# Eight-batch block of attention, gated MLPs and state-space scan with split weights

A Trainium2 kernel in raw Bass, and a series of changes to it. Each change is traced through the code, then its result is given.

The kernel runs eight batches through a software pipeline in which stages W, X, Y and Z of successive batches interleave in the order of `SCHED`. The sync engine loads each weight, float32 or int32, into a shared staging area inside `decay`, the scalar engine forms its fp16 high part and increments `w_hi`, and the vector engine forms its fp16 low part and increments `w_lo`. From `dn0` on these steps are placed at fixed points of `SCHED` by `HIGH_TURN` and `LOW_TURN`, and `EXACT_TURN` places sums of squares that show whether four low parts are all zero. The tensor engine multiplies the halves into eight PSUM banks, four for X and W and four for Y and Z. Semaphores order everything: `w_in`, `w_hi` and `w_lo` for the weights, `full` for the banks and one per intermediate result.

## The inputs

The reference program's inputs, by name, type and shape:

~~~text
L0_attn_x: float32 [8, 512, 256]
L0_attn_Wq: float32 [256, 256]
L0_attn_Wk: float32 [256, 256]
L0_attn_Wv: float32 [256, 256]
L0_attn_Wo: float32 [256, 256]
L0_ffn_wq_gate: int32 [704, 256]
L0_ffn_s_gate: float32 [704]
L0_ffn_wq_up: int32 [704, 256]
L0_ffn_s_up: float32 [704]
L0_ffn_wq_down: int32 [256, 704]
L0_ffn_s_down: float32 [256]
L1_attn_ln_w: float32 [256]
L1_attn_ln_b: float32 [256]
L1_attn_W_in: float32 [256, 1288]
L1_attn_dt_bias: float32 [8]
L1_attn_A_log: float32 [8]
L1_attn_D: float32 [8]
L1_attn_norm_w: float32 [512]
L1_attn_W_out: float32 [512, 256]
L1_attn_fc1_w: float32 [256, 1024]
L1_attn_fc1_b: float32 [1024]
L1_attn_fc2_w: float32 [1024, 256]
L1_attn_fc2_b: float32 [256]
L1_ffn_gate_w: float32 [704, 256]
L1_ffn_up_w: float32 [704, 256]
L1_ffn_down_w: float32 [256, 704]
L1_ffn_gate_s: float32 [704]
L1_ffn_up_s: float32 [704]
L1_ffn_down_s: float32 [256]
~~~

## The kernel

This version passes the check below. Parts that the changes do not touch are left out, as marked.

~~~python
from contextlib import ExitStack
import numpy as np
import concourse.bass as bass
from concourse import mybir
ALU = mybir.AluOpType
ACT = mybir.ActivationFunctionType
F32 = mybir.dt.float32
F16 = mybir.dt.float16
I32 = mybir.dt.int32
P = 128
NB, S, D = 8, 512, 256
KD = D // P
NT = S // P
HID = 704
NPAIR = HID // P
NMIX = NPAIR
NUP = 2 * NPAIR + 1
HALF = P // 2
DI, DXB, NH, HD = 512, 128, 8, 64
NG = 2
GH = NH // NG
INTER = 1024
KI = DI // P
KF = INTER // P
CZ, CX, CDT, CC = 0, DI, DI + 2 * DXB, DI + 2 * DXB + NH
NSMALL = 2 * DXB + NH
WIN = CC + DI
EPS = 1e-5
WS = 64.0
ZERO_POINT = 128.0
DECAY_FLOOR = -110.0
MASKED = -30000.0
SSM_DENOM = float(D) ** 0.5 / S
def at(b, per, k):
    return b * per + k
def plan(names, first):
    count, uses = [0] * 4, {}
    for i, name in enumerate(names):
        uses[name] = (first + i % 4, count[i % 4])
        count[i % 4] += 1
    return uses, {first + j: count[j] for j in range(4)}
QKV_USES = [f"{w}{m}" for m in range(KD) for w in "kvq"]
X_USES = ([f"o{i}" for i in range(NT // 2)] + [f"tr{m}" for m in range(KD)] + [f"up{t}" for t in range(NUP)]
          + [f"dn{i}" for i in range(NT // 2)] + QKV_USES + [f"hs{m}" for m in range(KD)])
SCHED = [("Z", "down"), ("Y", "gate"), ("Y", "proj"), ("X", "out"), ("Y", "decays"), ("Y", "seg", 0), ("Y", "seg", 1),
         ("X", "res"), ("Y", "seg", 2), ("Y", "seg", 3), ("Y", "fc1"), ("X", "tr"), ("Y", "fc2"), ("Y", "pairs", 0), ("Y", "pairs", 1),
         ("X", "up", 0, 3), ("Y", "chunk", 0), ("X", "up", 3, 4), ("Y", "pairs", 2), ("X", "up", 4, 5),
         ("Y", "turned", 0), ("Y", "chunk", 1), ("X", "up", 5, 6), ("Y", "pairs", 3), ("X", "up", 6, 8),
         ("Y", "turned", 1), ("Y", "chunk", 2), ("X", "up", 8, 11), ("Y", "turned", 2), ("Y", "chunk", 3),
         ("X", "down"), ("W", "split"), ("X", "sum", 0), ("X", "sum", 1), ("Y", "turned", 3), ("Y", "out"),
         ("W", "qkv", 0), ("W", "vh", 0), ("Y", "norm"), ("X", "hat"), ("W", "qkv", 1), ("Y", "tr"), ("X", "tr2"),
         ("W", "vh", 1), ("Y", "up", 0, 11),
         ("X", "hs"), ("X", "x2")]
EXACT = ("up0", "dn0", "up1", "dn1")
EXACT_TURN = {("X", "up", 0, 3): "up0", ("X", "up", 5, 6): "dn0", ("X", "down"): "up1", ("X", "sum", 1): "dn1",
              ("X", "tr2"): None}
HIGH_TURN = {("Y", "proj"): "dn0", ("X", "out"): "win", ("X", "res"): "fc1", ("X", "up", 3, 4): "wout",
             ("X", "up", 4, 5): "up1", ("X", "up", 6, 8): "fc2", ("X", "up", 8, 11): "dn1"}
LOW_TURN = {("Y", "proj"): "dn0", ("X", "res"): "win", ("X", "up", 0, 3): "fc1", ("X", "up", 4, 5): "wout",
            ("X", "up", 5, 6): "up1", ("X", "up", 8, 11): "fc2", ("X", "down"): "dn1"}
LAST_X = SCHED[:SCHED.index(("X", "up", 8, 11))] + [
    ("X", "up", 8, 9), ("Y", "turned", 2), ("Y", "chunk", 3), ("X", "up", 9, 11), ("Y", "turned", 3), ("Y", "out"),
    ("X", "down"), ("Y", "norm"), ("Y", "tr"), ("X", "sum", 0), ("Y", "up", 0, 2), ("X", "sum", 1), ("Y", "up", 2, 6),
    ("X", "hat"), ("Y", "up", 6, 11), ("X", "tr2"), ("X", "hs"), ("X", "x2")]
Y_PARTS = {"down": lambda: [f"dn{i}" for i in range(NT // 2)],
           "proj": lambda: [f"sm{i}" for i in range(NT)] + ["bt"] + [f"ct{j}" for j in range(GH)],
           "gate": lambda: [f"z{i}" for i in range(NT)], "decays": lambda: ["cum"],
           "seg": lambda c: [f"seg{c}_{g}" for g in range(NG)], "pairs": lambda c: [f"g{c}_{g}" for g in range(NG)],
           "chunk": lambda c: [f"yi{c}"] + ([f"yx{c}"] if c else []) + ([f"ds{c}"] if c < NT - 1 else []),
           "turned": lambda c: [f"ty{c}"], "fc1": lambda: [f"f{t}" for t in range(KF)],
           "fc2": lambda: [f"m{i}" for i in range(NT // 2)], "out": lambda: [f"o{i}" for i in range(NT // 2)],
           "norm": lambda: [],
           "tr": lambda: [f"tq{m}" for m in range(KD)], "up": lambda a, e: [f"up{t}" for t in range(a, e)]}
Y_USES = []
for ch, kind, *arg in [s for s in SCHED if s[0] == "Y"] + [s for s in SCHED if s[0] == "Z"]:
    Y_USES += Y_PARTS[kind](*arg)
XU, XN = plan(X_USES, 0)
QKV_COUNT = {k: sum(XU[u][0] == k for u in QKV_USES) for k in range(4)}
YU, YN = plan(Y_USES, 4)
USES = {"X": (XU, XN), "Y": (YU, YN)}
WEIGHTS = [
    ("wqkv", KD, 3 * D, False, WS), ("wo", KD, D, False, WS), ("up0", KD, NUP * P, True, 1.0),
    ("dn0", NPAIR + 1, D, True, 1.0), ("win", KD, WIN, False, WS), ("fc1", KD, INTER, False, WS),
    ("wout", KI, D, False, WS), ("up1", KD, NUP * P, False, 1.0), ("fc2", KF, D, False, WS),
    ("dn1", NPAIR + 1, D, False, 1.0)]
WIDX = {w[0]: i for i, w in enumerate(WEIGHTS)}
WIDE = ("up0", "win", "up1")
STAGE = max(k * c for n, k, c, _, _ in WEIGHTS if n in WIDE)
def same_stage_before(i):
    users = [j for j in range(i) if (WEIGHTS[j][0] in WIDE) == (WEIGHTS[i][0] in WIDE)]
    return users[-1] + 1 if users else 0
COLS = {"lnw": KD, "lnb": KD, "fc1b": KF, "normw": KI, "sup0": NUP, "sup1": NUP}
ROWS = {"dtb": NH, "alog": NH, "dskip": NH, "sdn0": D, "sdn1": D, "fc2b": D}
def starts(sizes):
    ends = np.cumsum([0] + list(sizes.values())).tolist()
    return dict(zip(sizes, ends))
def build(nc, ins, out):
    with ExitStack() as ctx:
        def sb(name, shape, dt=F32):
            return ctx.enter_context(nc.sbuf_tensor(name, shape, dt))
        def sem(name):
            return ctx.enter_context(nc.semaphore(name))
        bank = [ctx.enter_context(nc.psum_tensor(f"bank{i}", [P, 512], F32)) for i in range(8)]
        full = [sem(f"full{i}") for i in range(8)]
        hi = {n: sb(f"{n}_hi", [P, k, c], F16) for n, k, c, _, _ in WEIGHTS}
        lo = {n: sb(f"{n}_lo", [P, k, c], F16) for n, k, c, _, _ in WEIGHTS}
        decay = sb("decay", [P, (NT + 1) * NH * P])
        def stage(n, k, c):
            return decay[:, 0:k * c] if n in WIDE else decay[:, STAGE:STAGE + k * c]
        cols, rows = sb("cols", [P, sum(COLS.values())]), sb("rows", [P, sum(ROWS.values())])
        col = {n: cols[:, c:c + COLS[n]] for n, c in starts(COLS).items()}
        row = {n: rows[:, c:c + ROWS[n]] for n, c in starts(ROWS).items()}
        ident = sb("ident", [P, P])
        allone = sb("allone", [P, P])
        upto = sb("upto", [P, P])
        after = sb("after", [P, P])
        upto16, after16 = sb("upto16", [P, P], F16), sb("after16", [P, P], F16)
        negid = sb("negid", [P, P], F16)
        past = sb("past", [P, GH, P], F16)
        spare = sb("spare", [P, 1])
        rest = sb("rest", [P, len(EXACT)])
        all_exact = sb("all_exact", [1, 1], I32)
        half = sb("half", [P, NT])
        eps, ws2_di, ws2_eps = sb("eps", [P, NT]), sb("ws2_di", [P, NT]), sb("ws2_eps", [P, NT])
# ... lines 125 to 146 left out
        E = decay[:, 0:NT * NH * P].rearrange("p (c h t) -> p c h t", c=NT, h=NH)
# ... lines 148 to 157 left out
        ygh, ygl = sb("ygh", [P, KI, S], F16), sb("ygl", [P, KI, S], F16)
        wide_h, wide_l = sb("wide_h", [P, KF, S], F16), sb("wide_l", [P, KF, S], F16)
        glh, gll = wide_h, wide_l
        F = {}
        for ch in "XY":
            F[ch] = dict(
                r=sb(f"r{ch}", [P, NT, D]), xa=sb(f"xa{ch}", [P, NT, D]),
                stats=sb(f"stats{ch}", [P, NT, 6]), mv=sb(f"mv{ch}", [P, NT, 2]),
                ve=sb(f"ve{ch}", [P, NT]), rs=sb(f"rs{ch}", [P, NT]),
                th=xh if ch == "X" else hsh, tl=xl if ch == "X" else hsl,
                sg=sb(f"sg{ch}", [P, S]), h32=sb(f"h32{ch}", [P, 2, S]), hh=wide_h, hl=wide_l)
        gl32 = F["Y"]["h32"]
        vx, rx2, vy, hsc, twice = (sb(n, [P, NT]) for n in ("vx", "rx2", "vy", "hsc", "twice"))
        hat = F["X"]["xa"]
        yout = sb("yout", [P, NT, D])
        w_in = [sem("w_in_wide"), sem("w_in_narrow")]
        rows_in = sem("rows_in")
        w_hi, w_lo = sem("w_hi"), sem("w_lo")
        consts, masks, aneg_done, normws_done, zp_done = (
            sem(n) for n in ("consts", "masks", "aneg_done", "normws_done", "zp_done"))
        rest_done, exact_summed, exact_done = sem("rest_done"), sem("exact_summed"), sem("exact_done")
        xt_in, xn_in, stored = sem("xt_in"), sem("xn_in"), sem("stored")
        xh_done, xl_done, k_done, kv_done, cum_done, vh_done, vhh_done, vhl_done = (
            sem(n) for n in ("xh_done", "xl_done", "k_done", "kv_done", "cum_done", "vh_done", "vhh_done", "vhl_done"))
        C = {ch: {n: sem(f"{n}_{ch}") for n in (
            "part", "r", "stats", "mv", "ve", "rs", "xa", "th", "tl", "sg", "h", "hh", "hl")} for ch in "XY"}
        (rx2_done, vx_done, vxe_done, vy_done, hsc_done, twice_done, hat_done, x2_done, x2b_done, hs_done, hsh_done,
         hsl_done, bT_done, cT_done, xbn_done, dtz_done, z_done, absz_done, e_done, u_done, l_done, dt_step, dt_done,
         dta_done, a_done, ah_done, al_done, decs_done, Rh_done, Rl_done, E_done, W_done, xdt_done, xw_done, st_step, st_done, dx_done, yi_done,
         yb_done, y_done, yg_done, ss_done, rms_step, rms_done, ygh_done, ygl_done, gl_done, glh_done, gll_done,
         m_done, yhalf_done, yout_done) = (sem(n) for n in (
# ... lines 189 to 193 left out
        RN = {"X": NT, "Y": NT}
# ... lines 195 to 221 left out
        def wait_before(eng, signal, b, per, k):
            if not isinstance(b, int) or b:
                eng.wait_ge(signal, at(b, per, k - per))
        def filled(eng, ch, name, b):
            k, n = USES[ch][0][name]
            value = at(b, USES[ch][1][k], n + 1)
            if name in QKV_USES:
                value = at(b, XN[k], n + 1 - XN[k])
                if isinstance(b, int) and b == 0:
                    value = 1 + [u for u in QKV_USES if XU[u][0] == k].index(name)
            if ch == "X" and not (name in QKV_USES and isinstance(b, int) and b == 0):
                value = value + QKV_COUNT[k]
                if isinstance(b, int) and b == NB - 1 and name.startswith("hs"):
                    value -= QKV_COUNT[k]
            eng.wait_ge(full[k], value)
            return bank[k]
        def use(ch, name):
            return USES[ch][0][name][0]
# ... lines 240 to 251 left out
            def turns():
                turn(2, 1, 0, None)
                with eng.Fori(2, NB - 1) as i:
                    turn(i + 1, i, i - 1, i - 2)
                turn(None, NB - 1, NB - 2, NB - 3, LAST_X)
                turn(None, None, NB - 1, NB - 2)
                turn(None, None, None, NB - 1)
# ... lines 259 to 268 left out
        block = ctx.enter_context(nc.Block())
        @block.sync
        def _(sp):
            def load_xt(b):
                wait_before(sp, xl_done, b, 1, 1)
                sp.dma_start(xt[:], ins["xt"][bass.ds(b, 1)].rearrange("o (k p) s -> (o p) k s", p=P)).then_inc(xt_in, 16)
            def load_xn(b):
                wait_before(sp, C["X"]["r"], b, RN["X"], NT // 2)
                sp.dma_start(xn[:], ins["x"][bass.ds(b, 1)].rearrange("o (i p) d -> (o p) i d", p=P)).then_inc(xn_in, 16)
            def load_x(b):
                load_xt(b)
                load_xn(b)
            def store(b):
                sp.wait_ge(yout_done, b + 1)
                sp.dma_start(out[bass.ds(b, 1)].rearrange("o (i p) d -> (o p) i d", p=P), yout[:]).then_inc(stored, 16)
            for i, (n, k, c, integer, _) in enumerate(WEIGHTS):
                if same_stage_before(i):
                    sp.wait_ge(w_lo, same_stage_before(i))
                dst = stage(n, k, c)
                sp.dma_start(dst.bitcast(I32) if integer else dst, ins[n]).then_inc(w_in[n not in WIDE], 16)
                if n == "wqkv":
                    load_xt(0)
                if n == "wo":
                    load_xn(0)
                if n == "up0":
                    sp.dma_start(cols[:], ins["cols"]).then_inc(rows_in, 16)
                    sp.dma_start(rows[:], ins["rows"].partition_broadcast(P)).then_inc(rows_in, 16)
                if n == "win":
                    load_x(1)
            load_x(2)
            with sp.Fori(3, NB) as b:
                load_x(b)
                store(b - 3)
            for b in range(NB - 3, NB):
                store(b)
            sp.wait_ge(stored, 16 * NB + 1)
        @block.tensor
        def _(pe):
            def fill(ch, name, b):
                k, n = USES[ch][0][name]
                names = [u for u, (bank_, _) in USES[ch][0].items() if bank_ == k]
                ahead = lambda u: int(ch == "X" and u in QKV_USES)
                for back in range(1, len(names) + 1):
# ... lines 312 to 319 left out
            skipped = set()
            def three(dst, lh, ll, rh, rl, first=True, last=True, shared=False):
                passes = [(lh, rh)] + ([(lh, rl)] if rl is not None else []) + ([(ll, rh)] if ll is not None else [])
                for n, (a, c) in enumerate(passes):
                    end = nc.tensor.matmul(dst, a, c, start=first and n == 0, stop=last and n == len(passes) - 1,
                                           skip_group_check=shared)
                return end
            def low_part(w, *where):
                return None if w in skipped else lo[w][where]
            def product(dst, lh, ll, rh, rl, tiles, ready=None):
                for n, k in enumerate(tiles):
                    if ready:
                        ready(k)
                    last = three(dst, lh(k), ll(k), rh(k), rl(k), n == 0, n == len(tiles) - 1)
                return last
            def chan_tile(dst, w, c0, act_h, act_l, m=P, ready=None):
                return product(dst, lambda k: hi[w][:, k, c0:c0 + m], lambda k: low_part(w, slice(0, P), k, slice(c0, c0 + m)),
                               lambda k: act_h[:, k, :], lambda k: act_l[:, k, :], range(KD), ready)
            def tok_tile(dst, i, act_h, act_l, w, c0, n, tiles):
                return product(dst, lambda k: act_h[:, k, i * P:(i + 1) * P], lambda k: act_l[:, k, i * P:(i + 1) * P],
                               lambda k: hi[w][:, k, c0:c0 + n], lambda k: low_part(w, slice(0, P), k, slice(c0, c0 + n)),
                               tiles)
            def transposes(ch, b, names, src):
                for m in range(KD):
                    dst = fill(ch, names[m], b)
                    for i in range(NT):
                        last = nc.tensor.transpose(dst[:, i * P:(i + 1) * P], src[:, i, m * P:(m + 1) * P], ident[:])
                    last.then_inc(full[use(ch, names[m])], 1)
            def qkv(b, m):
                pe.wait_ge(xl_done, at(b, 1, 1))
                for w, c0 in (("k", D), ("v", 2 * D), ("q", 0)):
                    dst = fill("X", f"{w}{m}", b)
                    chan_tile(dst[:], "wqkv", c0 + m * P, xh, xl).then_inc(full[use("X", f"{w}{m}")], 1)
            def two_rows(dst, pair, a_h, a_l, w, k, end):
                for j in range(2):
# ... lines 355 to 367 left out
            def rows_of_two(dst, pair, a_h, a_l, w, tiles, ready):
                for k in range(tiles):
                    ready(k)
                    last = two_rows(dst, pair, a_h, a_l, w, k, k == tiles - 1)
                return last
            def attn_out(b):
                if isinstance(b, int) and b == 0:
                    pe.wait_ge(w_lo, WIDX["wo"] + 1)
                for i in range(NT // 2):
                    dst = fill("X", f"o{i}", b)
                    rows_of_two(dst, i, vhh, vhl, "wo", KD, lambda k: pe.wait_ge(vhl_done, at(b, KD, k + 1))
                                ).then_inc(full[use("X", f"o{i}")], 1)
            def x_tr(b):
                pe.wait_ge(C["X"]["xa"], at(b, 1, 1))
                transposes("X", b, ["tr0", "tr1"], F["X"]["xa"])
            def up(ch, w):
                def go(b, a, e):
                    if isinstance(b, int) and b == 0:
                        pe.wait_ge(w_lo, WIDX[w] + 1)
                    for t in range(a, e):
                        dst = fill(ch, f"up{t}", b)
                        chan_tile(dst[:], w, t * P, F[ch]["th"], F[ch]["tl"],
                                  ready=(lambda k: pe.wait_ge(C[ch]["tl"], at(b, KD, k + 1))) if t == 0 else None
                                  ).then_inc(full[use(ch, f"up{t}")], 1)
                return go
            def down(ch, w, b, i):
                if isinstance(b, int) and b == 0:
                    pe.wait_ge(w_lo, WIDX[w] + 1)
                dst = fill(ch, f"dn{i}", b)
                rows_of_two(dst, i, F[ch]["hh"], F[ch]["hl"], w, NPAIR + 1,
                            lambda k: pe.wait_ge(C[ch]["hl"], at(b, NPAIR + 1, k + 1))).then_inc(
                    full[use(ch, f"dn{i}")], 1)
            def x_down(b):
                for i in range(NT // 2):
                    down("X", "dn0", b, i)
            def z_down(b):
                if isinstance(b, int) and b == 0:
                    pe.wait_ge(w_lo, WIDX["dn1"] + 1)
                f = F["Y"]
                dst = [fill("Y", f"dn{i}", b) for i in range(NT // 2)]
# ... lines 408 to 413 left out
            def x_tr2(b):
                pe.wait_ge(hat_done, at(b, 1, 1))
                transposes("X", b, ["hs0", "hs1"], hat)
            def proj(b):
                for i in range(NT):
                    dst = fill("Y", f"sm{i}", b)
                    tok_tile(dst[:, 0:NSMALL], i, hsh, hsl, "win", CX, NSMALL, range(KD)).then_inc(
                        full[use("Y", f"sm{i}")], 1)
                dst = fill("Y", "bt", b)
                chan_tile(dst[:], "win", CX + DXB, hsh, hsl).then_inc(full[use("Y", "bt")], 1)
                for j in range(GH):
                    dst = fill("Y", f"ct{j}", b)
                    chan_tile(dst[:], "win", CC + j * P, hsh, hsl).then_inc(full[use("Y", f"ct{j}")], 1)
            def decays(b):
                dst = fill("Y", "cum", b)
# ... lines 429 to 434 left out
            def gate(b):
                if isinstance(b, int) and b == 0:
                    pe.wait_ge(w_lo, len(WEIGHTS))
                pe.wait_ge(hsl_done, at(b, KD, KD))
                for i in range(NT):
                    dst = fill("Y", f"z{i}", b)
                    tok_tile(dst[:], i, hsh, hsl, "win", CZ, DI, range(KD)).then_inc(full[use("Y", f"z{i}")], 1)
            def seg(b, c):
                for g in range(NG):
# ... lines 444 to 448 left out
                    nc.tensor.matmul(dst[:], after16[:], Rl[c % 2][:, group, :], start=False, stop=False)
                    nc.tensor.matmul(dst[:], negid[:], past[:], start=False, stop=True).then_inc(
                        full[use("Y", f"seg{c}_{g}")], 1)
            def pairs(b, c):
                tok_part = slice(c * P, (c + 1) * P)
                for g in range(NG):
# ... lines 455 to 458 left out
                    part = slice(g * HD, (g + 1) * HD)
                    nc.tensor.matmul(dst[:], bT[part, tok_part], cT[part, :, tok_part], start=True, stop=True).then_inc(
                        full[use("Y", f"g{c}_{g}")], 1)
            def chunk(b, c):
# ... lines 463 to 484 left out
            def turned(b, c):
                dst = fill("Y", f"ty{c}", b)
                pe.wait_ge(yg_done, at(b, NT, c + 1))
                for k in range(KI):
                    last = nc.tensor.transpose(dst[:, k * P:(k + 1) * P], yy[:, c % 2, k * P:(k + 1) * P], ident[:])
                last.then_inc(full[use("Y", f"ty{c}")], 1)
            def fc1(b):
                for t in range(KF):
                    dst = fill("Y", f"f{t}", b)
                    chan_tile(dst[:], "fc1", t * P, hsh, hsl).then_inc(full[use("Y", f"f{t}")], 1)
            def fc2(b):
                for i in range(NT // 2):
                    dst = fill("Y", f"m{i}", b)
                    rows_of_two(dst, i, glh, gll, "fc2", KF, lambda k: pe.wait_ge(gll_done, at(b, KF, k + 1))
                                ).then_inc(full[use("Y", f"m{i}")], 1)
            def y_out(b):
# ... lines 501 to 506 left out
            def y_tr(b):
                pe.wait_ge(C["Y"]["xa"], at(b, 1, 1))
                transposes("Y", b, ["tq0", "tq1"], F["Y"]["xa"])
            def rest_sum(name):
                if name is not None:
                    return
                pe.wait_ge(rest_done, len(EXACT))
                for n in range(len(EXACT)):
                    last = nc.tensor.matmul(bank[4][:, 0:1], allone[:], rest[:, n:n + 1], start=n == 0,
# ... lines 516 to 525 left out
                    turns()
            pe.wait_ge(masks, 7)
            pe.wait_ge(w_lo, WIDX["wqkv"] + 1)
            per_engine(pe, {
                "rest": rest_sum, "both ways": both_ways,
                ("W", "qkv"): qkv, ("X", "out"): attn_out, ("X", "tr"): x_tr, ("X", "up"): up("X", "up0"),
                ("X", "down"): x_down, ("X", "tr2"): x_tr2, ("Y", "proj"): proj, ("Y", "gate"): gate,
                ("Y", "decays"): decays, ("Y", "seg"): seg, ("Y", "pairs"): pairs, ("Y", "chunk"): chunk,
                ("Y", "turned"): turned, ("Y", "fc1"): fc1, ("Y", "fc2"): fc2, ("Y", "out"): y_out,
                ("Y", "tr"): y_tr, ("Y", "up"): up("Y", "up1"), ("Z", "down"): z_down})
        @block.scalar
        def _(act):
            def weight(name):
                i = WIDX[name]
                n, k, c, integer, scale = WEIGHTS[i]
                act.wait_ge(w_in[n not in WIDE], 16 * sum((w[0] in WIDE) == (n in WIDE) for w in WEIGHTS[:i + 1]))
                src, dst = stage(n, k, c), hi[n][:].rearrange("p k c -> p (k c)")
                if n == "wout":
                    act.wait_ge(normws_done, 1)
                    for kk in range(KI):
                        last = nc.scalar.activation(hi[n][:, kk, :], src[:, kk * c:(kk + 1) * c], ACT.Copy,
                                                    scale=normws[:, kk:kk + 1])
                elif integer:
                    act.wait_ge(zp_done, 1)
                    last = nc.scalar.activation(dst, src.bitcast(I32), ACT.Identity, bias=zero_point[:], scale=scale)
                else:
                    last = nc.scalar.activation(dst, src, ACT.Copy, scale=scale)
                last.then_inc(w_hi, 1)
            def rest_of(name):
                if name is None:
                    return
                n = EXACT.index(name)
                act.wait_ge(w_lo, WIDX[name] + 1)
                if n:
                    act.wait_ge(rest_done, n)
                flat = lo[name][:].rearrange("p k c -> p (k c)")
                scratch = zs[:].rearrange("p c d -> p (c d)").bitcast(F16)[:, 0:flat.shape[-1]]
                nc.scalar.activation(scratch, flat, ACT.Square, accum_out=rest[:, n:n + 1]).then_inc(rest_done, 1)
            def split(b):
                act.wait_ge(xt_in, at(b, 16, 16))
                nc.scalar.copy(xh[:], xt[:]).then_inc(xh_done, 1)
            def qkv(b, m):
                src = filled(act, "X", f"k{m}", b)
                nc.scalar.activation(ksb[:, m, :], src[:], ACT.Copy, scale=WS ** -2).then_inc(k_done, 1)
            def vh(b, m):
                act.wait_ge(vh_done, at(b, KD, m + 1))
                nc.scalar.copy(vhh[:, m, :], vh32[:, m, :]).then_inc(vhh_done, 1)
            def split_tr(ch, names):
                def go(b):
                    for m in range(KD):
                        src = filled(act, ch, names[m], b)
                        nc.scalar.copy(F[ch]["th"][:, m, :], src[:]).then_inc(C[ch]["th"], 1)
                return go
            def up(ch, scales):
                def go(b, a, e):
                    f = F[ch]
                    for t in range(a, e):
                        p0, p1 = (0, P) if t < 2 * NPAIR else (HALF, P)
                        pair = t // 2 if t < 2 * NPAIR else NPAIR
                        if t % 2 == 0:
                            src = filled(act, ch, f"up{t}", b)
                            if pair:
                                act.wait_ge(C[ch]["h"], at(b, NPAIR + 1, pair))
                            if t < 2 * NPAIR:
                                nc.scalar.activation(f["sg"][:], src[:], ACT.Silu,
                                                     scale=col[scales][:, t:t + 1]).then_inc(C[ch]["sg"], 1)
                            else:
                                nc.scalar.activation(f["sg"][HALF:P, :], src[0:HALF, :], ACT.Silu,
                                                     scale=col[scales][0:HALF, t:t + 1]).then_inc(C[ch]["sg"], 1)
                        if t % 2 or t == 2 * NPAIR:
                            act.wait_ge(C[ch]["h"], at(b, NPAIR + 1, pair + 1))
                            nc.scalar.copy(f["hh"][p0:P, pair, :], f["h32"][p0:P, pair % 2, :]).then_inc(C[ch]["hh"], 1)
                return go
            def x_tr2(b):
                for m in range(KD):
                    src = filled(act, "X", f"hs{m}", b)
                    nc.scalar.activation(hs32[:, m, :], src[:], ACT.Identity, bias=col["lnb"][:, m:m + 1],
                                         scale=col["lnw"][:, m:m + 1]).then_inc(hs_done, 1)
            def proj(b):
                for i in range(NT):
                    src = filled(act, "Y", f"sm{i}", b)
                    nc.scalar.activation(xbn[:, i, :], src[:, 0:2 * DXB], ACT.Copy, scale=1 / WS).then_inc(xbn_done, 1)
                act.preload_act_table_set("natural_log_exp_and_others")
                src = filled(act, "Y", "bt", b)
                nc.scalar.activation(bT[:], src[:], ACT.Copy, scale=1 / WS).then_inc(bT_done, 1)
                for j in range(GH):
                    if j == 0:
                        act.wait_ge(absz_done, at(b, 1, 1))
                        nc.scalar.activation(dte[:], dta[:], ACT.Exp, scale=-1.0).then_inc(e_done, 1)
                    if j == 1:
                        act.wait_ge(u_done, at(b, 1, 1))
                        nc.scalar.activation(dtl[:], dtu[:], ACT.Ln).then_inc(l_done, 1)
                    src = filled(act, "Y", f"ct{j}", b)
                    nc.scalar.activation(cT[:, j, :], src[:], ACT.Copy, scale=1 / WS).then_inc(cT_done, 1)
            def decays(b):
                src = filled(act, "Y", "cum", b)
                nc.scalar.activation(decs[:].rearrange("p w c h -> p (w c h)"), src[:, 0:3 * NT * NH], ACT.Exp).then_inc(
                    decs_done, 1)
            def gate(b):
                for i in range(NT):
                    src = filled(act, "Y", f"z{i}", b)
                    nc.scalar.activation(zs[:, i, :], src[:], ACT.Silu, scale=1 / WS).then_inc(z_done, 1)
            def seg(b, c):
                for g in range(NG):
                    src = filled(act, "Y", f"seg{c}_{g}", b)
                    nc.scalar.activation(E[:, c, g * GH:(g + 1) * GH, :].rearrange("p h t -> p (h t)"), src[:],
                                         ACT.Exp).then_inc(E_done, 1)
            def turned(b, c):
                act.wait_ge(yg_done, at(b, NT, c + 1))
                if c:
                    act.wait_ge(ss_done, at(b, NT, c))
                nc.scalar.activation(sq[:], yy[:, c % 2, :], ACT.Square, accum_out=ss[:, c:c + 1]).then_inc(ss_done, 1)
                src = filled(act, "Y", f"ty{c}", b)
                nc.scalar.copy(ygh[:, :, c * P:(c + 1) * P], src[:].rearrange("p (k t) -> p k t", k=KI)).then_inc(
                    ygh_done, 1)
            def fc1(b):
                for t in range(KF):
                    src = filled(act, "Y", f"f{t}", b)
                    if t >= 2:
                        act.wait_ge(gll_done, at(b, KF, t - 1))
                    nc.scalar.activation(gl32[:, t % 2, :], src[:], ACT.Gelu_apprx_tanh, bias=col["fc1b"][:, t:t + 1],
                                         scale=1 / WS).then_inc(gl_done, 1)
            weight("wqkv")
            split(0)
            weight("wo")
            act.wait_ge(rows_in, 16 * 2)
            nc.scalar.activation(aneg[:], row["alog"][:], ACT.Exp).then_inc(aneg_done, 1)
            per_engine(act, {
# ... lines 654 to 659 left out
        def _(dve):
# ... lines 661 to 665 left out
            for tile, value in ((half, -0.5), (eps, EPS), (ws2_di, WS ** 2 / DI), (ws2_eps, WS ** 2 * EPS)):
                v.memset(tile[:], value).then_inc(consts, 1)
            def weight(name):
                i = WIDX[name]
                n, k, c, integer, scale = WEIGHTS[i]
                src, high, low_ = stage(n, k, c), hi[n], lo[n]
                dve.wait_ge(w_hi, i + 1)
                if n == "wout":
                    for kk in range(KI):
                        last = v.scalar_tensor_tensor(out=low_[:, kk, :], in0=src[:, kk * c:(kk + 1) * c],
                                                      scalar=normws[:, kk:kk + 1], in1=high[:, kk, :],
                                                      op0=ALU.mult, op1=ALU.subtract)
                else:
                    last = v.scalar_tensor_tensor(out=low_[:].rearrange("p k c -> p (k c)"),
                                                  in0=src.bitcast(I32) if integer else src,
                                                  scalar=-ZERO_POINT if integer else scale,
                                                  in1=high[:].rearrange("p k c -> p (k c)"),
                                                  op0=ALU.add if integer else ALU.mult, op1=ALU.subtract)
                last.then_inc(w_lo, 1)
            def low(out, src, high):
                return v.tensor_tensor(out, src, high, ALU.subtract)
# ... lines 687 to 696 left out
            def normed(ch, out, scale, done):
                f = F[ch]
                for i in range(NT):
                    last = v.tensor_scalar(out[:, i, :], f["r"][:, i, :], f["mv"][:, i, 0:1], scale[:, i:i + 1],
                                           ALU.subtract, ALU.mult)
                last.then_inc(done, 1)
            def split(b):
                dve.wait_ge(xh_done, at(b, 1, 1))
                low(xl[:], xt[:], xh[:]).then_inc(xl_done, 1)
# ... lines 706 to 730 left out
            def split_tr(ch, names):
                def go(b):
                    for m in range(KD):
                        dve.wait_ge(C[ch]["th"], at(b, KD, m + 1))
                        low(F[ch]["tl"][:, m, :], bank[use(ch, names[m])][:], F[ch]["th"][:, m, :]).then_inc(
                            C[ch]["tl"], 1)
                return go
            def up(ch, scales):
# ... lines 739 to 752 left out
                return go
            def down(ch, scale_row, b, i):
                f = F[ch]
                src = filled(dve, ch, f"dn{i}", b)
# ... lines 757 to 769 left out
            def x_sum(b, i):
                down("X", "sdn0", b, i)
                if i:
                    norm_stats("X", b, 1)
            def x_hat(b):
                dve.wait_ge(hsc_done, at(b, 1, 1))
                normed("X", hat, hsc, hat_done)
            def x_x2(b):
                dve.wait_ge(twice_done, at(b, 1, 1))
                normed("X", x2, twice, x2_done)
            def x_hs(b):
                for m in range(KD):
                    dve.wait_ge(hs_done, at(b, KD, m + 1))
                    v.tensor_copy(hsh[:, m, :], hs32[:, m, :]).then_inc(hsh_done, 1)
                    dve.wait_ge(hsh_done, at(b, KD, m + 1))
                    low(hsl[:, m, :], hs32[:, m, :], hsh[:, m, :]).then_inc(hsl_done, 1)
            def proj(b):
                for i in range(NT):
                    src = filled(dve, "Y", f"sm{i}", b)
# ... lines 789 to 792 left out
                v.scalar_tensor_tensor(out=dta[:], in0=dtz[:], scalar=-1.0, in1=dtz[:], op0=ALU.mult,
                                       op1=ALU.max).then_inc(absz_done, 1)
                dve.wait_ge(e_done, at(b, 1, 1))
                v.tensor_scalar(dtu[:], dte[:], 1.0, None, ALU.add).then_inc(u_done, 1)
# ... lines 797 to 803 left out
                dve.wait_ge(l_done, at(b, 1, 1))
                v.tensor_tensor(dtq[:], dtq[:], dtl[:], ALU.max).then_inc(dt_step, 1)
                dve.wait_ge(dt_step, at(b, 9, 4))
                v.tensor_tensor(dtq[:], dtq[:], dtd[:], ALU.min).then_inc(dt_step, 1)
# ... lines 808 to 817 left out
                v.scalar_tensor_tensor(out=dt[:].rearrange("p c h -> p (c h)"), in0=dtz[:], scalar=0.0, in1=dtq[:],
                                       op0=ALU.max, op1=ALU.add).then_inc(dt_done, 1)
                dve.wait_ge(dt_done, at(b, 1, 1))
                v.tensor_tensor(dta[:].rearrange("p (c h) -> p c h", c=NT), dt[:],
                                aneg[:].unsqueeze(1).to_broadcast([P, NT, NH]), ALU.mult).then_inc(dta_done, 1)
                dve.wait_ge(dta_done, at(b, 1, 1))
                v.tensor_scalar(aexp[:].rearrange("p c h -> p (c h)"), dta[:], DECAY_FLOOR, None, ALU.max).then_inc(
                    a_done, 1)
                dve.wait_ge(a_done, at(b, 1, 1))
# ... lines 827 to 831 left out
            def seg(b, c):
                if c < NT - 2:
                    exponents(b, c + 2)
# ... lines 835 to 842 left out
            def pairs(b, c):
                for g in range(NG):
                    src = filled(dve, "Y", f"g{c}_{g}", b)
                    dve.wait_ge(E_done, at(b, NT * NG, c * NG + g + 1))
                    w = E[:, c, g * GH:(g + 1) * GH, :].rearrange("p h t -> p (h t)")
                    v.tensor_tensor(w, src[:], w, ALU.mult).then_inc(W_done, 1)
# ... lines 849 to 878 left out
            def turned(b, c):
                dve.wait_ge(ygh_done, at(b, NT, c + 1))
                tok_part = slice(c * P, (c + 1) * P)
                low(ygl[:, :, tok_part], bank[use("Y", f"ty{c}")][:].rearrange("p (k t) -> p k t", k=KI),
                    ygh[:, :, tok_part]).then_inc(ygl_done, 1)
            def fc1(b):
                for t in range(KF):
                    dve.wait_ge(gl_done, at(b, KF, t + 1))
                    v.tensor_copy(glh[:, t, :], gl32[:, t % 2, :]).then_inc(glh_done, 1)
            def fc2(b):
                dve.wait_ge(x2b_done, at(b, 1, 1))
                for i in range(NT // 2):
# ... lines 891 to 905 left out
            def y_norm(b):
                f = F["Y"]
                dve.wait_ge(C["Y"]["rs"], at(b, 2, 1))
                normed("Y", f["xa"], f["rs"], C["Y"]["xa"])
            def exact(name):
                if name is None:
                    dve.wait_ge(exact_summed, 1)
                    v.tensor_scalar(all_exact[:], bank[4][0:1, 0:1], 0.0, None, ALU.is_equal).then_inc(exact_done, 1)
# ... lines 914 to 917 left out
            dve.wait_ge(rows_in, 16 * 2)
            v.tensor_scalar(normws[:], col["normw"][:], WS, None, ALU.mult).then_inc(normws_done, 1)
            dve.wait_ge(aneg_done, 1)
            v.tensor_scalar(aneg[:], aneg[:], -1.0, None, ALU.mult).then_inc(aneg_done, 1)
# ... lines 922 to 930 left out
        def _(pool):
            g = nc.gpsimd
            for tile, value in ((ident, 0.0), (upto, 1.0), (after, 1.0), (upto16, 1.0), (after16, 1.0), (negid, 0.0),
                                (past, 1.0)):
                g.memset(tile[:], value).then_inc(consts, 1)
            pool.wait_ge(consts, 13)
            g.affine_select(out=ident[:], in_=ident[:], pattern=[[-1, P]], compare_op=ALU.not_equal, fill=1.0, base=0,
# ... lines 938 to 950 left out
            def inv_root(ch, b, turn):
                f, c = F[ch], C[ch]
                pool.wait_ge(c["mv"], at(b, 2, turn + 1))
                g.tensor_tensor(f["ve"][:], f["mv"][:, :, 1], eps[:], ALU.add).then_inc(c["ve"], 1)
                pool.wait_ge(c["ve"], at(b, 2, turn + 1))
                g.tensor_tensor(f["rs"][:], f["ve"][:], half[:], ALU.pow).then_inc(c["rs"], 1)
            def vh(b, m):
                pool.wait_ge(vhh_done, at(b, KD, m + 1))
                g.tensor_tensor(vhl[:, m, :], vh32[:, m, :], vhh[:, m, :], ALU.subtract).then_inc(vhl_done, 1)
# ... lines 960 to 992 left out
            def x_x2(b):
                pool.wait_ge(x2_done, at(b, 1, 1))
                g.tensor_tensor(x2[:], x2[:], row["fc2b"][:].unsqueeze(1).to_broadcast([P, NT, D]), ALU.add).then_inc(
                    x2b_done, 1)
            def proj(b):
                for c in range(2):
                    exponents(b, c)
            def seg(b, c):
                if c < NT - 2:
                    exponents(b, c + 2)
# ... lines 1003 to 1041 left out
            def turned(b, c):
# ... lines 1043 to 1049 left out
                g.tensor_tensor(rms[:], rms[:], half[:], ALU.pow).then_inc(rms_done, 1)
            def fc1(b):
                for t in range(KF):
                    pool.wait_ge(glh_done, at(b, KF, t + 1))
                    g.tensor_tensor(gll[:, t, :], gl32[:, t % 2, :], glh[:, t, :], ALU.subtract).then_inc(gll_done, 1)
# ... lines 1055 to 1059 left out
def ktiles(w):
    k, c = w.shape
    if k % P:
        w = np.concatenate([w, w[k // P * P:]])
    return np.ascontiguousarray(w.reshape(-1, P, c).transpose(1, 0, 2)).reshape(P, -1)
def up_order(gate, up):
    parts = []
    for t in range(NPAIR):
        parts += [gate[t * P:(t + 1) * P], up[t * P:(t + 1) * P]]
    return np.concatenate(parts + [gate[NPAIR * P:], up[NPAIR * P:]])
def columns(v):
    return np.ascontiguousarray(v.reshape(-1, P).T)
def kernel(**inputs):
# ... lines 1073 to 1092 left out
    ins = {n: nc.dram_tensor(f"in_{n}", v.shape, mybir.dt.from_np(v.dtype), kind="ExternalInput").ap()
           for n, v in arrays.items()}
    out = nc.dram_tensor("out", (NB, S, D), F32, kind="ExternalOutput").ap()
# ... lines 1096 to 1099 left out
~~~

## The check

Each version is built for the chip and then run in the instruction-level simulator with its race detector on. The run must end, and the outputs must be finite and agree with the reference within bounds. A version can fail by a data race (a PSUM bank conflict among them), a semaphore race, a deadlock, NaN or inf, wrong values, a read of memory that it has not written, or a refusal by the build. The simulator fills memory that was never written with NaN and refuses most reads of bytes that still belong to an earlier tile.

## Change 1, to the kernel above

~~~diff
--- before.py
+++ after.py
@@ -51,13 +51,13 @@
          ("W", "qkv", 0), ("W", "vh", 0), ("Y", "norm"), ("X", "hat"), ("W", "qkv", 1), ("Y", "tr"), ("X", "tr2"),
          ("W", "vh", 1), ("Y", "up", 0, 11),
          ("X", "hs"), ("X", "x2")]
-EXACT = ("up0", "dn0", "up1", "dn1")
-EXACT_TURN = {("X", "up", 0, 3): "up0", ("X", "up", 5, 6): "dn0", ("X", "down"): "up1", ("X", "sum", 1): "dn1",
+EXACT = ("up0", "dn0", "dn1", "up1")
+EXACT_TURN = {("X", "up", 4, 5): "up0", ("X", "up", 6, 8): "dn0", ("W", "split"): "dn1", ("X", "sum", 1): "up1",
               ("X", "tr2"): None}
-HIGH_TURN = {("Y", "proj"): "dn0", ("X", "out"): "win", ("X", "res"): "fc1", ("X", "up", 3, 4): "wout",
-             ("X", "up", 4, 5): "up1", ("X", "up", 6, 8): "fc2", ("X", "up", 8, 11): "dn1"}
-LOW_TURN = {("Y", "proj"): "dn0", ("X", "res"): "win", ("X", "up", 0, 3): "fc1", ("X", "up", 4, 5): "wout",
-            ("X", "up", 5, 6): "up1", ("X", "up", 8, 11): "fc2", ("X", "down"): "dn1"}
+HIGH_TURN = {("Y", "proj"): "dn0", ("X", "out"): "win", ("X", "tr"): "fc1", ("X", "up", 0, 3): "dn1",
+             ("X", "up", 3, 4): "wout", ("X", "up", 5, 6): "up1", ("X", "up", 8, 11): "fc2"}
+LOW_TURN = {("Y", "proj"): "dn0", ("X", "res"): "win", ("X", "up", 0, 3): "fc1", ("X", "up", 3, 4): "dn1",
+            ("X", "up", 5, 6): "wout", ("X", "up", 6, 8): "up1", ("X", "down"): "fc2"}
 LAST_X = SCHED[:SCHED.index(("X", "up", 8, 11))] + [
     ("X", "up", 8, 9), ("Y", "turned", 2), ("Y", "chunk", 3), ("X", "up", 9, 11), ("Y", "turned", 3), ("Y", "out"),
     ("X", "down"), ("Y", "norm"), ("Y", "tr"), ("X", "sum", 0), ("Y", "up", 0, 2), ("X", "sum", 1), ("Y", "up", 2, 6),
@@ -81,14 +81,13 @@
 WEIGHTS = [
     ("wqkv", KD, 3 * D, False, WS), ("wo", KD, D, False, WS), ("up0", KD, NUP * P, True, 1.0),
     ("dn0", NPAIR + 1, D, True, 1.0), ("win", KD, WIN, False, WS), ("fc1", KD, INTER, False, WS),
-    ("wout", KI, D, False, WS), ("up1", KD, NUP * P, False, 1.0), ("fc2", KF, D, False, WS),
-    ("dn1", NPAIR + 1, D, False, 1.0)]
+    ("dn1", NPAIR + 1, D, False, 1.0), ("wout", KI, D, False, WS), ("up1", KD, NUP * P, False, 1.0),
+    ("fc2", KF, D, False, WS)]
 WIDX = {w[0]: i for i, w in enumerate(WEIGHTS)}
-WIDE = ("up0", "win", "up1")
-STAGE = max(k * c for n, k, c, _, _ in WEIGHTS if n in WIDE)
-def same_stage_before(i):
-    users = [j for j in range(i) if (WEIGHTS[j][0] in WIDE) == (WEIGHTS[i][0] in WIDE)]
-    return users[-1] + 1 if users else 0
+STAGES = [("up0", "win", "up1"), ("wqkv", "wo", "dn0", "fc1", "wout", "fc2"), ("dn1",)]
+STAGE_OF = {n: i for i, names in enumerate(STAGES) for n in names}
+WIDE = max(k * c for n, k, c, _, _ in WEIGHTS if STAGE_OF[n] == 0)
+LOADS = ["wqkv", "wo", "up0", "dn0", "dn1", "win", "fc1", "wout", "up1", "fc2"]
 COLS = {"lnw": KD, "lnb": KD, "fc1b": KF, "normw": KI, "sup0": NUP, "sup1": NUP}
 ROWS = {"dtb": NH, "alog": NH, "dskip": NH, "sdn0": D, "sdn1": D, "fc2b": D}
 def starts(sizes):
@@ -106,7 +105,8 @@
         lo = {n: sb(f"{n}_lo", [P, k, c], F16) for n, k, c, _, _ in WEIGHTS}
         decay = sb("decay", [P, (NT + 1) * NH * P])
         def stage(n, k, c):
-            return decay[:, 0:k * c] if n in WIDE else decay[:, STAGE:STAGE + k * c]
+            start, tile = [(0, decay[:]), (WIDE, decay[:]), (0, cT[:].rearrange("p j s -> p (j s)"))][STAGE_OF[n]]
+            return tile[:, start:start + k * c]
         cols, rows = sb("cols", [P, sum(COLS.values())]), sb("rows", [P, sum(ROWS.values())])
         col = {n: cols[:, c:c + COLS[n]] for n, c in starts(COLS).items()}
         row = {n: rows[:, c:c + ROWS[n]] for n, c in starts(ROWS).items()}
@@ -170,7 +170,7 @@
         vx, rx2, vy, hsc, twice = (sb(n, [P, NT]) for n in ("vx", "rx2", "vy", "hsc", "twice"))
         hat = F["X"]["xa"]
         yout = sb("yout", [P, NT, D])
-        w_in = [sem("w_in_wide"), sem("w_in_narrow")]
+        w_in = [sem("w_in_wide"), sem("w_in_narrow"), sem("w_in_c")]
         rows_in = sem("rows_in")
         w_hi, w_lo = sem("w_hi"), sem("w_lo")
         consts, masks, aneg_done, normws_done, zp_done = (
@@ -281,11 +281,13 @@
             def store(b):
                 sp.wait_ge(yout_done, b + 1)
                 sp.dma_start(out[bass.ds(b, 1)].rearrange("o (i p) d -> (o p) i d", p=P), yout[:]).then_inc(stored, 16)
-            for i, (n, k, c, integer, _) in enumerate(WEIGHTS):
-                if same_stage_before(i):
-                    sp.wait_ge(w_lo, same_stage_before(i))
+            for n in LOADS:
+                _, k, c, integer, _ = WEIGHTS[WIDX[n]]
+                before = STAGES[STAGE_OF[n]][:STAGES[STAGE_OF[n]].index(n)]
+                if before:
+                    sp.wait_ge(w_lo, WIDX[before[-1]] + 1)
                 dst = stage(n, k, c)
-                sp.dma_start(dst.bitcast(I32) if integer else dst, ins[n]).then_inc(w_in[n not in WIDE], 16)
+                sp.dma_start(dst.bitcast(I32) if integer else dst, ins[n]).then_inc(w_in[STAGE_OF[n]], 16)
                 if n == "wqkv":
                     load_xt(0)
                 if n == "wo":
@@ -293,7 +295,7 @@
                 if n == "up0":
                     sp.dma_start(cols[:], ins["cols"]).then_inc(rows_in, 16)
                     sp.dma_start(rows[:], ins["rows"].partition_broadcast(P)).then_inc(rows_in, 16)
-                if n == "win":
+                if n == "wout":
                     load_x(1)
             load_x(2)
             with sp.Fori(3, NB) as b:
@@ -538,7 +540,7 @@
             def weight(name):
                 i = WIDX[name]
                 n, k, c, integer, scale = WEIGHTS[i]
-                act.wait_ge(w_in[n not in WIDE], 16 * sum((w[0] in WIDE) == (n in WIDE) for w in WEIGHTS[:i + 1]))
+                act.wait_ge(w_in[STAGE_OF[n]], 16 * (STAGES[STAGE_OF[n]].index(n) + 1))
                 src, dst = stage(n, k, c), hi[n][:].rearrange("p k c -> p (k c)")
                 if n == "wout":
                     act.wait_ge(normws_done, 1)
@@ -597,6 +599,8 @@
                             nc.scalar.copy(f["hh"][p0:P, pair, :], f["h32"][p0:P, pair % 2, :]).then_inc(C[ch]["hh"], 1)
                 return go
             def x_tr2(b):
+                if isinstance(b, int) and b == 0:
+                    act.wait_ge(w_lo, WIDX["dn1"] + 1)
                 for m in range(KD):
                     src = filled(act, "X", f"hs{m}", b)
                     nc.scalar.activation(hs32[:, m, :], src[:], ACT.Identity, bias=col["lnb"][:, m:m + 1],
~~~

The change stages `dn1` in `cT` on a third semaphore, reorders the weights, their loads and their high, low and exactness turns, and makes `x_tr2` wait on `w_lo` for the first batch. Two things are to be checked: whether `cT` holds `dn1` untouched until its low part is formed, and whether every `w_in`, `w_hi` and `w_lo` wait matches the new orders and can be met.

`dn1` is the only user of its stage, 1536 of the 4 × 512 columns of `cT`, so its load awaits no low part. Its high part comes at `("X", "up", 0, 3)`, its low part at `("X", "up", 3, 4)`. The scalar engine's `proj` overwrites `cT`, and for batch 0 it needs banks that the tensor engine fills after `pe.wait_ge(w_lo, len(WEIGHTS))` in `gate`. All ten low parts precede that overwrite, and the wait for 7 in `x_tr2` puts the low part of `dn1` before the earlier overwrite there, since `hs32` is part of `cT`.

In `SCHED` order both turn tables read `dn0`, `win`, `fc1`, `dn1`, `wout`, `up1`, `fc2`, which is `WEIGHTS` from index 3, so `WIDX` plus one names the right `w_hi` and `w_lo` increment. `LOADS` keeps each stage's order, so the `w_in` waits rise to 48, 96 and 16. `fc1`, `wout`, `up1` and `fc2` await the low parts of `dn0`, `fc1`, `win` and `wout`, each formed before their own high turn. `EXACT` follows its turns, so `rest_done` reaches 1, 2 and 3.

Verdict: it passes the check.

Result: the version passed the check.

## Change 2, on top of change 1

~~~diff
--- before.py
+++ after.py
@@ -51,8 +51,8 @@
          ("W", "qkv", 0), ("W", "vh", 0), ("Y", "norm"), ("X", "hat"), ("W", "qkv", 1), ("Y", "tr"), ("X", "tr2"),
          ("W", "vh", 1), ("Y", "up", 0, 11),
          ("X", "hs"), ("X", "x2")]
-EXACT = ("up0", "dn0", "dn1", "up1")
-EXACT_TURN = {("X", "up", 4, 5): "up0", ("X", "up", 6, 8): "dn0", ("W", "split"): "dn1", ("X", "sum", 1): "up1",
+EXACT = ("up0", "dn0", "up1", "dn1")
+EXACT_TURN = {("X", "up", 4, 5): "up0", ("X", "up", 6, 8): "dn0", ("X", "up", 8, 11): "dn1", ("X", "down"): "up1",
               ("X", "tr2"): None}
 HIGH_TURN = {("Y", "proj"): "dn0", ("X", "out"): "win", ("X", "tr"): "fc1", ("X", "up", 0, 3): "dn1",
              ("X", "up", 3, 4): "wout", ("X", "up", 5, 6): "up1", ("X", "up", 8, 11): "fc2"}
@@ -295,7 +295,7 @@
                 if n == "up0":
                     sp.dma_start(cols[:], ins["cols"]).then_inc(rows_in, 16)
                     sp.dma_start(rows[:], ins["rows"].partition_broadcast(P)).then_inc(rows_in, 16)
-                if n == "wout":
+                if n == "win":
                     load_x(1)
             load_x(2)
             with sp.Fori(3, NB) as b:
~~~

The change swaps `up1` and `dn1` in `EXACT`, moves their exactness sums to earlier turns, and issues `load_x(1)` after `win` instead of after `wout`. Two things are to be checked: whether the `rest_done` count each `rest_of` call waits for is reached by the calls issued before it, and whether the waits in `load_x(1)` can be met before the later weight loads are issued.

`EXACT` gives `up1` index 2 and `dn1` index 3, while `EXACT_TURN` calls `dn1` at `("X", "up", 8, 11)` and `up1` at the later `("X", "down")`. `rest_of` issues `act.wait_ge(rest_done, n)`, and each call adds one to `rest_done`. Only `up0` and `dn0` come first, so the count is 2 where `dn1` waits for 3. The missing increment belongs to `up1`, later on the same queue, and the Trainium skill's page "PSUM — Partial Sum Buffer" calls the scalar engine's queue strict FIFO. The scalar engine waits for itself.

`load_xt(1)` waits for `xl_done` 1, given by the split of batch 0, and `load_xn(1)` for `at(1, 4, -2)` = 2 of the four `r` counts of batch 0. This place does not decide, since `rest_done` lacks its third count even with every weight loaded.

The split of batch 1 stands behind the blocked wait, so `xh_done` and `xl_done` stay at 1. The vector engine's split, `qkv` on the tensor engine and `load_xt(2)` each want 2, and all engines stop.

Verdict: it deadlocks.

Result: the version deadlocked.

~~~text
DeadlockException: Deadlock detected!
simulate(): machine quiescent with 31 timeline(s) still parked — deadlock:
  core 0 I-373: parked on SemWait { wait: SyncWait { sync_type: semaphore, id: 126, ant_name: Some("xl_done"), wait_mode: sem_ge_imm, wait_value: Some(2), wait_reg: None }, receive_overhead_ns: 12 }
  core 0 I-7148: parked on DeviceAcquire { device: Engine { engine: Activation, component: WAIT_STAGE }, role: OTHER, parts: DeviceParts { mask: 65535, mode: 0 } }
  core 0 I-7148: parked on SemWait { wait: SyncWait { sync_type: semaphore, id: 119, ant_name: Some("rest_done"), wait_mode: sem_ge_imm, wait_value: Some(3), wait_reg: None }, receive_overhead_ns: 8 }
  core 0 I-7150: parked on DeviceAcquire { device: Engine { engine: Activation, component: WAIT_STAGE }, role: OTHER, parts: DeviceParts { mask: 65535, mode: 0 } }
[cut]
~~~

## Change 3, to the kernel above

~~~diff
--- before.py
+++ after.py
@@ -51,13 +51,13 @@
          ("W", "qkv", 0), ("W", "vh", 0), ("Y", "norm"), ("X", "hat"), ("W", "qkv", 1), ("Y", "tr"), ("X", "tr2"),
          ("W", "vh", 1), ("Y", "up", 0, 11),
          ("X", "hs"), ("X", "x2")]
-EXACT = ("up0", "dn0", "up1", "dn1")
-EXACT_TURN = {("X", "up", 0, 3): "up0", ("X", "up", 5, 6): "dn0", ("X", "down"): "up1", ("X", "sum", 1): "dn1",
+EXACT = ("up0", "dn0", "dn1", "up1")
+EXACT_TURN = {("X", "up", 4, 5): "up0", ("X", "up", 6, 8): "dn0", ("W", "split"): "dn1", ("X", "sum", 1): "up1",
               ("X", "tr2"): None}
-HIGH_TURN = {("Y", "proj"): "dn0", ("X", "out"): "win", ("X", "res"): "fc1", ("X", "up", 3, 4): "wout",
-             ("X", "up", 4, 5): "up1", ("X", "up", 6, 8): "fc2", ("X", "up", 8, 11): "dn1"}
-LOW_TURN = {("Y", "proj"): "dn0", ("X", "res"): "win", ("X", "up", 0, 3): "fc1", ("X", "up", 4, 5): "wout",
-            ("X", "up", 5, 6): "up1", ("X", "up", 8, 11): "fc2", ("X", "down"): "dn1"}
+HIGH_TURN = {("Y", "proj"): "dn0", ("X", "out"): "win", ("X", "tr"): "fc1", ("X", "up", 0, 3): "dn1",
+             ("X", "up", 3, 4): "wout", ("X", "up", 5, 6): "up1", ("X", "up", 8, 11): "fc2"}
+LOW_TURN = {("Y", "proj"): "dn0", ("X", "res"): "win", ("X", "up", 0, 3): "fc1", ("X", "up", 3, 4): "dn1",
+            ("X", "up", 5, 6): "wout", ("X", "up", 6, 8): "up1", ("X", "down"): "fc2"}
 LAST_X = SCHED[:SCHED.index(("X", "up", 8, 11))] + [
     ("X", "up", 8, 9), ("Y", "turned", 2), ("Y", "chunk", 3), ("X", "up", 9, 11), ("Y", "turned", 3), ("Y", "out"),
     ("X", "down"), ("Y", "norm"), ("Y", "tr"), ("X", "sum", 0), ("Y", "up", 0, 2), ("X", "sum", 1), ("Y", "up", 2, 6),
~~~

The change reorders `EXACT` and moves entries of `EXACT_TURN`, `HIGH_TURN` and `LOW_TURN`, with `dn1` now ahead of `wout`, while `WEIGHTS` stays as it was. Two things are to be checked: whether the `w_in` count awaited for `dn1` can be reached at its new high turn, and whether each `w_hi` and `w_lo` count taken from `WIDX` still stands for the weight it names.

`weight("dn1")` now runs at `("X", "up", 0, 3)`. With seven narrow names in `WEIGHTS[:10]` it waits for 16 × 7 = 112 on `w_in_narrow`. The sync engine issues `dn1` last, behind `fc2`, whose load waits for `w_lo` 7, the count meant for the low part of `wout`. Each low part still missing needs `w_hi` 7 or more, but the next high part after `dn1`, that of `wout`, has its turn at `("X", "up", 3, 4)`, behind the blocked wait in a queue that the Trainium skill's page "PSUM — Partial Sum Buffer" calls strict FIFO. Of the narrow weights only `wqkv`, `wo`, `dn0`, `fc1` and `wout` can load, 80 of 112, and the circle is closed. `sg` of X does not pass 2, since tile 4 is a later turn, so the tensor engine never gets that bank back for tile 8.

The counts hold a second fault. `WIDX["dn1"]` is 9, so its low part at `("X", "up", 3, 4)` wants `w_hi` 10 where `dn1` would be only the seventh high part. That wait stands at a later turn than the scalar engine's, and the circle above is closed without it.

Verdict: it deadlocks.

Result: the version deadlocked.

~~~text
DeadlockException: Deadlock detected!
simulate(): machine quiescent with 47 timeline(s) still parked — deadlock:
  core 0 I-269: parked on DeviceAcquire { device: Engine { engine: PE, component: WAIT_STAGE }, role: OTHER, parts: DeviceParts { mask: 65535, mode: 0 } }
  core 0 I-269: parked on SemWait { wait: SyncWait { sync_type: semaphore, id: 141, ant_name: Some("sg_X"), wait_mode: sem_ge_imm, wait_value: Some(3), wait_reg: None }, receive_overhead_ns: 29 }
  core 0 I-270: parked on DeviceAcquire { device: Engine { engine: PE, component: WAIT_STAGE }, role: OTHER, parts: DeviceParts { mask: 65535, mode: 0 } }
  core 0 I-271: parked on DeviceAcquire { device: Engine { engine: PE, component: WAIT_STAGE }, role: OTHER, parts: DeviceParts { mask: 65535, mode: 0 } }
[cut]
~~~
